# A change to a kernel

A Trainium2 kernel in Tile. Each change is traced through the code before it is run; then its result is given, and at the end why.

## The inputs

From the reference program:

~~~python
kernel_name = 'mk_conv_preact_d2_conv_nhwc96_29db72'
~~~

The reference program's inputs, by name, type and shape:

~~~text
x: float32 [1, 64, 64, 96]
L0_conv_in_proj_w: float32 [96, 384]
L0_conv_conv_w: float32 [192, 1, 3, 3]
L0_conv_conv_b: float32 [192]
L0_conv_x_proj_w: float32 [192, 38]
L0_conv_dt_proj_w: float32 [6, 192]
L0_conv_dt_proj_b: float32 [192]
L0_conv_A_log: float32 [192, 16]
L0_conv_D_skip: float32 [192]
L0_conv_out_proj_w: float32 [192, 96]
L0_conv_ln_g: float32 [192]
L0_conv_ln_b: float32 [192]
L1_conv_W_in: float32 [384, 96]
L1_conv_conv_w: float32 [192, 3]
L1_conv_conv_b: float32 [192]
L1_conv_W_x: float32 [38, 192]
L1_conv_W_dt: float32 [192, 6]
L1_conv_b_dt: float32 [192]
L1_conv_A_log: float32 [192, 16]
L1_conv_D: float32 [192]
L1_conv_W_out: float32 [96, 192]
~~~

## The kernel

This version passes the check below. Lines that stand in the diff are not repeated here, as marked.

~~~python
from contextlib import ExitStack
import numpy as np
import concourse.bass as bass
import concourse.tile as tile
from concourse import mybir
from concourse._compat import with_exitstack
from concourse.masks import make_identity
F32 = mybir.dt.float32
AF = mybir.ActivationFunctionType
ALU = mybir.AluOpType
PSUM = bass.MemoryType.PSUM
DRAM = bass.MemoryType.DRAM
H = W = 64
L = H * W
C = 96
DI = 192
NS = 16
R = 6
E = R + 2 * NS
P = 128
HALF = DI - P
GRP = 3
NB = 512
NCH = L // NB
CH = 1024
NSC = L // CH
GN_EPS = 1e-5
LN_EPS = 1e-5
UNITS = ([(n,) for n in range(NS)], [(n, n + NS // 2) for n in range(NS // 2)])
A_COL = (0, NS)
CB, DTB, DSK, LNG, LNB, ALOG = 0, 2, 4, 6, 8, 10
NVEC = ALOG + NS + NS // 2
def _log1p_coefficients(degree=9):
    cheb, poly = np.polynomial.chebyshev, np.polynomial.polynomial
    nodes = np.cos((np.arange(degree + 1) + 0.5) * np.pi / (degree + 1))
    at = (nodes + 1) / 2
    in_x = cheb.cheb2poly(cheb.chebfit(nodes, np.log1p(at) / at, degree))
    out = np.zeros(1)
    for a in in_x[::-1]:
# ... lines 40 to 45 stand in the diff
def group_norm_scale(nc, sb, ps, grp, stats, name):
    mv = sb.tile([C, 2], F32, name=f"mv_{name}")
    nc.vector.bn_aggr(mv, stats)
    mean, dev, rstd = (sb.tile([C, 1], F32, name=f"{x}_{name}") for x in ("mean", "dev", "rstd"))
    p0 = ps.tile([C, 1], F32, tag="gn", name=f"gn0_{name}")
    nc.tensor.matmul(p0, grp, mv[:, 0:1], start=True, stop=True)
    nc.vector.tensor_scalar(mean, p0, 1.0 / GRP, None, ALU.mult)
    nc.vector.tensor_sub(dev, mv[:, 0:1], mean)
    nc.vector.scalar_tensor_tensor(dev, dev, dev, mv[:, 1:2], ALU.mult, ALU.add)
    p1 = ps.tile([C, 1], F32, tag="gn", name=f"gn1_{name}")
    nc.tensor.matmul(p1, grp, dev, start=True, stop=True)
    nc.vector.tensor_scalar(rstd, p1, 1.0 / GRP, GN_EPS, ALU.mult, ALU.add)
    nc.scalar.activation(rstd, rstd, AF.Sqrt)
    nc.vector.reciprocal(rstd, rstd)
    return mean, rstd
def load_layer(nc, sb, vec, w_z, w_x, dt_w, w_out, name):
    lay = {}
    lay["vec"] = sb.tile([P, NVEC], F32, name=f"vec_{name}")
    nc.sync.dma_start(lay["vec"], vec)
    lay["A"] = sb.tile([P, NVEC - ALOG], F32, name=f"A_{name}")
    nc.scalar.activation(lay["A"], lay["vec"][:, ALOG:], AF.Exp)
    nc.vector.tensor_scalar(lay["A"], lay["A"], -1.0, None, ALU.mult)
    lay["w_z"] = sb.tile([C, 2, P], F32, name=f"wz_{name}")
    nc.scalar.dma_start(lay["w_z"], w_z)
    lay["dt_w"] = sb.tile([R, 2, P], F32, name=f"dtw_{name}")
    nc.scalar.dma_start(lay["dt_w"], dt_w)
    for key, src, n in (("w_x", w_x, E), ("w_out", w_out, C)):
        lay[key] = [
            sb.tile([P, n], F32, name=f"{key}0_{name}"),
            sb.tile([HALF, n], F32, name=f"{key}1_{name}"),
        ]
        nc.sync.dma_start(lay[key][0], src[0:P])
        nc.sync.dma_start(lay[key][1], src[P:DI])
    return lay
def over_inner(nc, out, w, rhs0, rhs1):
    nc.tensor.matmul(out, w[0], rhs0, start=True, stop=False)
    nc.tensor.matmul(out, w[1], rhs1, start=False, stop=True)
def conv_in(nc, lay, u, sb, ps, w_in, conv_w, taps, shifted, dbl, name):
    wi = sb.tile([C, 2 * P], F32, name=f"wi_{name}")
    nc.sync.dma_start(wi, w_in)
    cw = sb.tile([C, taps, 2 * P], F32, name=f"cw_{name}")
    nc.scalar.dma_start(
        cw.rearrange("p k d -> p (k d)"),
        conv_w.rearrange("o k d -> o (k d)").to_broadcast([C, taps * 2 * P]),
    )
    for k in range(taps):
        nc.vector.tensor_mul(cw[:, k, :], cw[:, k, :], wi)
    for c in range(NCH):
        col = bass.ts(c, NB)
        for t in range(2):
            pc = ps.tile([P, NB], F32, tag="conv", bufs=3, name=f"pc_{name}_{c}_{t}")
            for k in range(taps):
                nc.tensor.matmul(
                    pc, cw[:, k, t * P : (t + 1) * P], shifted(c, k),
                    start=(k == 0), stop=(k == taps - 1),
                )
            nc.scalar.activation(
                u[:, t, col], pc, AF.Silu, bias=lay["vec"][:, CB + t : CB + t + 1]
            )
        pd = ps.tile([E, NB], F32, tag="dbl", bufs=2, name=f"pd_{name}_{c}")
        over_inner(nc, pd, lay["w_x"], u[:, 0, col], u[0:HALF, 1, col])
        nc.vector.tensor_copy(dbl[:, col], pd)
def make_dt(nc, tc, lay, t, dt, dbl_dram, name):
    bias = lay["vec"][:, DTB + t : DTB + t + 1]
    with tc.tile_pool(name=f"dt_{name}", bufs=2) as sb, tc.tile_pool(
        name=f"dtp_{name}", bufs=2, space=PSUM
    ) as ps:
        for c in range(NCH):
            col = bass.ts(c, NB)
            low = sb.tile([R, NB], F32, tag="low", name=f"low_{name}_{c}")
            nc.sync.dma_start(low, dbl_dram[0:R, col])
            pv = ps.tile([P, NB], F32, tag="pv", name=f"pv_{name}_{c}")
            nc.tensor.matmul(pv, lay["dt_w"][:, t, :], low, start=True, stop=True)
            e = sb.tile([P, NB], F32, tag="e", name=f"e_{name}_{c}")
            nc.scalar.activation(e, pv, AF.Abs, bias=bias)
            nc.scalar.activation(e, e, AF.Exp, scale=-1.0)
            nc.vector.tensor_scalar(dt[:, col], pv, bias, 0.0, ALU.add, ALU.max)
            p = sb.tile([P, NB], F32, tag="p", name=f"p_{name}_{c}")
            nc.vector.tensor_scalar(p, e, LOG1P[-1], None, ALU.mult)
            for a in LOG1P[-2::-1]:
                nc.vector.scalar_tensor_tensor(p, p, a, e, ALU.add, ALU.mult)
            nc.vector.tensor_add(dt[:, col], dt[:, col], p)
def load_states(nc, out, dbl_dram, first, states, c):
    share = P // len(states)
    for i, n in enumerate(states):
        row = dbl_dram[first + n : first + n + 1, bass.ts(c, CH)]
        nc.sync.dma_start(out[i * share : (i + 1) * share, :], row.to_broadcast([share, CH]))
def scan_tile(nc, lay, t, dt, w, gates, dbl_dram, fold, gate_bias, y, pools, name):
    units = UNITS[t]
    for ui, states in enumerate(units):
        a = lay["A"][:, A_COL[t] + ui : A_COL[t] + ui + 1]
        tag = f"{name}_{ui}"
        b, cc, da = [], [], []
        for c in range(NSC):
            b.append(pools["B"].tile([P, CH], F32, tag="B", name=f"B_{tag}_{c}"))
            load_states(nc, b[c], dbl_dram, R, states, c)
            cc.append(pools["C"].tile([P, CH], F32, tag="C", name=f"C_{tag}_{c}"))
            load_states(nc, cc[c], dbl_dram, R + NS, states, c)
            da.append(pools["dA"].tile([P, CH], F32, tag="dA", name=f"dA_{tag}_{c}"))
            nc.scalar.activation(da[c], dt[:, bass.ts(c, CH)], AF.Exp, scale=a)
        for gi, (backward, cum) in enumerate(gates):
            start = ui == 0 and gi == 0
            stop = ui == len(units) - 1 and gi == len(gates) - 1
            carry = 0.0
            for c in range(NSC)[:: -1 if backward else 1]:
                col = bass.ts(c, CH)
                if gi == 0:
                    nc.vector.tensor_mul(b[c], b[c], w[:, col])
                if cum is None:
                    f, into = b[c], b[c]
                else:
                    into = pools["g"].tile([P, CH], F32, tag="g", name=f"g_{tag}_{gi}_{c}")
                    nc.scalar.activation(into, cum[:, col], AF.Sigmoid, scale=a, bias=gate_bias)
                    nc.vector.tensor_mul(into, into, b[c])
                    f = into
                h = pools["h"].tile([P, CH], F32, tag="h", name=f"h_{tag}_{gi}_{c}")
                if backward:
                    nc.vector.tensor_tensor_scan(
                        reverse(h), reverse(da[c]), reverse(f), carry, ALU.mult, ALU.add
                    )
                    carry = h[:, 0:1]
                else:
                    nc.vector.tensor_tensor_scan(h, da[c], f, carry, ALU.mult, ALU.add)
                    carry = h[:, CH - 1 : CH]
                nc.vector.tensor_mul(into, h, cc[c])
                for k in range(CH // NB):
                    nc.tensor.matmul(
# ... lines 173 to 218 stand in the diff
            eng.dma_start(
# ... lines 220 to 237 stand in the diff
                pad[:, 1 + c * rows : 1 + (c + 1) * rows, 1 : W + 1],
# ... lines 239 to 247 stand in the diff
        nc.sync.dma_start(dbl_rows, dbl)
        dblc = sb.tile([E, L], F32, name="dblc")
        nc.vector.tensor_copy(
            dblc.rearrange("p (w h) -> p w h", h=H), dbl.rearrange("p (h w) -> p w h", w=W)
        )
        nc.scalar.dma_start(dbl_cols, dblc)
    for t in range(2):
        with tc.tile_pool(name=f"seq{t}", bufs=5) as seq:
            def seq_tile(name):
# ... lines 257 to 281 stand in the diff
                        to.rearrange("p (w h) -> p w h", h=H), of.rearrange("p (h w) -> p w h", w=W)
                    )
# ... lines 284 to 310 stand in the diff
            over_inner(nc, pm, mones, u[:, 0, col], u[0:HALF, 1, col])
            sq = sb.tile([P, 2, NB], F32, tag="sq", name=f"sq_{c}")
            for t in range(2):
                nc.vector.tensor_sub(u[:, t, col], u[:, t, col], pm)
                nc.scalar.activation(sq[:, t, :], u[:, t, col], AF.Square)
# ... lines 316 to 322 stand in the diff
                    u[:, t, col], u[:, t, col], gsc[t], sd, ALU.mult, ALU.mult
                )
        for c in range(NCH):
            col = bass.ts(c, NB)
            xc = sb.tile([C, NB], F32, tag="xc", name=f"xc_{c}")
            nc.sync.dma_start(xc, xT_dram[:, col])
            xn = sb.tile([C, NB], F32, tag="xn", name=f"xn_{c}")
# ... lines 330 to 348 stand in the diff
                pad1[:, 2 + c * NB : 2 + (c + 1) * NB], x1[:, bass.ts(c, NB)],
                mean1, rstd1, ALU.subtract, ALU.mult,
# ... lines 351 to 364 stand in the diff
                pools = {
                    k: st.enter_context(tc.tile_pool(name=f"{k}1_{t}", bufs=n))
                    for k, n in (("B", 6), ("C", 6), ("dA", 6), ("h", 3))
                }
# ... lines 369 to 380 stand in the diff
        for c in range(NCH):
            col = bass.ts(c, NB)
# ... lines 383 to 406 stand in the diff
    columns = [_tiles(v).reshape(2, P).T for v in (conv_b, dt_b, d, g, b)]
    low, high = a_log[P:, : NS // 2], a_log[P:, NS // 2 :]
    return np.concatenate([*columns, a_log[:P], np.concatenate([low, high])], axis=1)
def kernel(**inputs):
    import concourse.bacc as _bacc
    from concourse.bass_utils import run_bass_kernel_spmd as _run
    i = {k: np.asarray(v) for k, v in inputs.items()}
    l0 = {k[len("L0_conv_") :]: v for k, v in i.items() if k.startswith("L0_conv_")}
    l1 = {k[len("L1_conv_") :]: v for k, v in i.items() if k.startswith("L1_conv_")}
    w_in1 = l1["W_in"].T
    none = l1["D"]
    arrays = {
        "x": i["x"].reshape(L, C),
        "w_in0": _tiles(l0["in_proj_w"][:, :DI]),
        "w_z0": _tiles(l0["in_proj_w"][:, DI:]).reshape(C, 2, P),
        "cw0": _tiles(l0["conv_w"].reshape(DI, 9).T)[None],
        "w_x0": l0["x_proj_w"],
        "dt_w0": _tiles(l0["dt_proj_w"]).reshape(R, 2, P),
        "w_out0": l0["out_proj_w"],
        "vec0": _vectors(
            l0["conv_b"], l0["dt_proj_b"], l0["D_skip"], l0["ln_g"], l0["ln_b"], l0["A_log"]
        ),
        "w_in1": _tiles(w_in1[:, :DI]),
        "w_z1": _tiles(w_in1[:, DI:]).reshape(C, 2, P),
        "cw1": _tiles(l1["conv_w"].T)[None],
        "w_x1": l1["W_x"].T,
        "dt_w1": _tiles(l1["W_dt"].T).reshape(R, 2, P),
        "w_out1": l1["W_out"].T,
        "vec1": _vectors(l1["conv_b"], l1["b_dt"], l1["D"], none, none, l1["A_log"]),
    }
    arrays = {k: np.ascontiguousarray(v) for k, v in arrays.items()}
    nc = _bacc.Bacc("TRN2", target_bir_lowering=False, num_devices=1)
    args = [
        nc.dram_tensor(f"in_{k}", v.shape, mybir.dt.from_np(v.dtype), kind="ExternalInput").ap()
        for k, v in arrays.items()
    ]
    args.append(nc.dram_tensor("out_0", (L, C), F32, kind="ExternalOutput").ap())
    with tile.TileContext(nc) as tc:
        tile_kernel(tc, *args)
    r = _run(nc, [{f"in_{k}": v for k, v in arrays.items()}], core_ids=[0])
    return r.results[0]["out_0"].reshape(i["x"].shape)
~~~

## The check

Each version is built for the chip and then run in the instruction-level simulator with its race detector on. The run must end, and the outputs must be finite and agree with the reference within bounds. A version can fail by a data race, a semaphore race, a deadlock, NaN or inf, wrong values, a read of memory that it has not written, or a refusal by the build. The simulator fills memory that was never written with NaN and refuses most reads of bytes that still belong to an earlier tile. Tile gives a tile its slot at its first write; tiles of one tag take their slots in the order in which the code first writes them, while other ready work may be reordered; a deadlock over slots is found when the kernel is built.

## Change 1, to the kernel above

~~~diff
--- before.py
+++ after.py
@@ -40,6 +40,32 @@
         out = poly.polyadd(poly.polymul(out, [-1.0, 2.0]), [a])
     return [float(a) for a in out]
 LOG1P = _log1p_coefficients()
+WCLASS = ((0, 1, 160), (1, 2, 80), (2, 4, 56), (4, 16, 32))
+DIRS = 4
+WT = 192
+WIN = WCLASS[0][2]
+GONE = -105.0
+def _log1p_quadratics(degree=8):
+    cheb, poly = np.polynomial.chebyshev, np.polynomial.polynomial
+    nodes = np.cos((np.arange(degree + 1) + 0.5) * np.pi / (degree + 1))
+    at = (nodes + 1) / 2
+    in_x = cheb.cheb2poly(cheb.chebfit(nodes, np.log1p(at) / at, degree))
+    p = np.zeros(1)
+    for a in in_x[::-1]:
+        p = poly.polyadd(poly.polymul(p, [-1.0, 2.0]), [a])
+    roots = [z for z in poly.polyroots(p) if z.imag > 0]
+    assert len(roots) == degree // 2
+    return float(p[-1]), [(-float(z.real), float(z.imag) ** 2) for z in roots]
+LOG1P_S, LOG1P_Q = _log1p_quadratics()
+def free(ap, *dims, at=0):
+    return bass.AP(ap.tensor, ap.offset + at, [list(ap.ap[0]), *(list(d) for d in dims)])
+def window_classes(t):
+    found, at = [], 0
+    for lo, hi, steps in WCLASS:
+        hi = min(hi, NS // (1 + t))
+        found.append((lo, hi - lo, steps, at))
+        at += (hi - lo) * DIRS * steps
+    return found, at
 def reverse(ap):
     part, (step, n) = ap.ap
     return bass.AP(ap.tensor, ap.offset + (n - 1) * step, [list(part), [-step, n]])
@@ -173,46 +199,14 @@
                         y[:, c * CH + k * NB : c * CH + (k + 1) * NB],
                         fold[t], into[:, bass.ts(k, NB)], start=start, stop=stop,
                     )
-@with_exitstack
-def tile_kernel(
-    ctx: ExitStack, tc: tile.TileContext, x, w_in0, w_z0, cw0, w_x0, dt_w0, w_out0, vec0,
-    w_in1, w_z1, cw1, w_x1, dt_w1, w_out1, vec1, out,
-):
-    nc = tc.nc
-    const = ctx.enter_context(tc.tile_pool(name="const", bufs=1))
-    dram = ctx.enter_context(tc.tile_pool(name="dram", bufs=1, space=DRAM))
-    inner = ctx.enter_context(tc.tile_pool(name="inner", bufs=1))
-    ident = const.tile([P, P], F32, name="ident")
-    make_identity(nc, ident)
-    both = const.tile([P, P], F32, name="both")
-    nc.vector.tensor_copy(both, ident)
-    nc.vector.tensor_add(both[:, 0:HALF], both[:, 0:HALF], ident[:, HALF:P])
-    nc.vector.tensor_copy(both[:, HALF:P], both[:, 0:HALF])
-    fold = (ident, both)
-    grp = const.tile([C, C], F32, name="grp")
-    nc.gpsimd.memset(grp, 1.0)
-    for sign, base in ((1, 0), (-1, GRP - 1)):
-        nc.gpsimd.affine_select(
-            out=grp, in_=grp, compare_op=ALU.is_ge, fill=0.0, base=base,
-            pattern=[[-GRP * sign, C // GRP], [0, GRP]], channel_multiplier=sign,
-        )
-    ones = const.tile([P, P], F32, name="ones")
-    nc.gpsimd.memset(ones, 1.0)
-    gate_bias = const.tile([P, 1], F32, name="gate_bias")
-    nc.gpsimd.memset(gate_bias, -float(np.log(np.float64(np.float32(1e-12)))))
-    ln_eps = const.tile([P, 1], F32, name="ln_eps")
-    nc.gpsimd.memset(ln_eps, LN_EPS)
-    lay0 = load_layer(nc, const, vec0, w_z0, w_x0, dt_w0, w_out0, "0")
-    lay1 = load_layer(nc, const, vec1, w_z1, w_x1, dt_w1, w_out1, "1")
-    d4 = const.tile([P, 2], F32, name="d4")
-    nc.vector.tensor_scalar(d4, lay0["vec"][:, DSK : DSK + 2], 4.0, None, ALU.mult)
-    xT_dram = dram.tile([C, L], F32, name="xT_dram")
-    dbl_rows = dram.tile([E, L], F32, name="dbl_rows")
-    dbl_cols = dram.tile([E, L], F32, name="dbl_cols")
-    dbl_1 = dram.tile([E, L], F32, name="dbl_1")
-    u = inner.tile([P, 2, L], F32, tag="u", name="u0")
-    with tc.tile_pool(name="a", bufs=1) as sb, tc.tile_pool(name="ap", bufs=1, space=PSUM) as ps:
-        xt = sb.tile([P, L // P, C], F32, name="xt")
+def layer0_front(nc, tc, out, keep, k, x, xT_dram, name):
+    pad = out.tile([C, H + 2, W + 2], F32, name=f"pad{name}")
+    nc.gpsimd.memset(pad, 0.0)
+    norm = keep.tile([C, 2], F32, name=f"norm0{name}")
+    with tc.tile_pool(name=f"front{name}", bufs=1) as sb, tc.tile_pool(
+        name=f"frontp{name}", bufs=1, space=PSUM
+    ) as ps:
+        xt = sb.tile([P, L // P, C], F32, name=f"xt{name}")
         for q in range(4):
             n = L // P // 4
             eng = nc.sync if q % 2 == 0 else nc.scalar
@@ -220,18 +214,16 @@
                 xt[:, q * n : (q + 1) * n, :],
                 x[q * n * P : (q + 1) * n * P].rearrange("(c p) d -> p c d", p=P),
             )
-        xT = sb.tile([C, L], F32, name="xT")
-        stats = sb.tile([C, NCH, nc.vector.BN_STATS_DIM], F32, name="stats0")
+        xT = sb.tile([C, L], F32, name=f"xT{name}")
+        stats = sb.tile([C, NCH, nc.vector.BN_STATS_DIM], F32, name=f"stats0{name}")
         for c in range(NCH):
-            pt = ps.tile([C, NB], F32, tag="tr", bufs=2, name=f"pt_{c}")
-            for k in range(NB // P):
-                nc.tensor.transpose(pt[:, bass.ts(k, P)], xt[:, c * (NB // P) + k, :], ident)
+            pt = ps.tile([C, NB], F32, tag="tr", bufs=2, name=f"pt{name}_{c}")
+            for j in range(NB // P):
+                nc.tensor.transpose(pt[:, bass.ts(j, P)], xt[:, c * (NB // P) + j, :], k["ident"])
             nc.scalar.copy(xT[:, bass.ts(c, NB)], pt)
             nc.vector.bn_stats(stats[:, c, :], xT[:, bass.ts(c, NB)])
         nc.sync.dma_start(xT_dram, xT)
-        mean0, rstd0 = group_norm_scale(nc, const, ps, grp, stats, "0")
-        pad = sb.tile([C, H + 2, W + 2], F32, name="pad")
-        nc.gpsimd.memset(pad, 0.0)
+        mean0, rstd0 = group_norm_scale(nc, sb, ps, k["grp"], stats, f"0{name}")
         rows = NB // W
         for c in range(NCH):
             nc.vector.tensor_scalar(
@@ -239,9 +231,217 @@
                 xT[:, bass.ts(c, NB)].rearrange("p (h w) -> p h w", w=W),
                 mean0, rstd0, ALU.subtract, ALU.mult,
             )
+        nc.vector.tensor_copy(norm[:, 0:1], mean0)
+        nc.vector.tensor_copy(norm[:, 1:2], rstd0)
+    return pad, (norm[:, 0:1], norm[:, 1:2])
+def tap_weights(nc, sb, w_in, conv_w, taps, name):
+    wi = sb.tile([C, 2 * P], F32, name=f"wi_{name}")
+    nc.sync.dma_start(wi, w_in)
+    cw = sb.tile([C, taps, 2 * P], F32, name=f"cw_{name}")
+    nc.scalar.dma_start(
+        cw.rearrange("p k d -> p (k d)"),
+        conv_w.rearrange("o k d -> o (k d)").to_broadcast([C, taps * 2 * P]),
+    )
+    for j in range(taps):
+        nc.vector.tensor_mul(cw[:, j, :], cw[:, j, :], wi)
+    return cw
+def softplus(nc, sb, dt, pv, bias, k, shape, name):
+    e, acc, q = (sb.tile([P, *shape], F32, tag=f"sp{n}", name=f"sp{n}_{name}") for n in "eaq")
+    nc.scalar.activation(e, pv, AF.Abs, bias=bias)
+    nc.scalar.activation(e, e, AF.Exp, scale=-1.0)
+    nc.scalar.activation(dt, pv, AF.Relu, bias=bias)
+    of = e
+    for i, (_, b) in enumerate(LOG1P_Q):
+        if i:
+            q = sb.tile([P, *shape], F32, tag="spq", name=f"spq_{name}_{i}")
+        nc.scalar.activation(q, e, AF.Square, bias=k["quad"][:, i : i + 1])
+        nc.vector.scalar_tensor_tensor(acc, q, b, of, ALU.add, ALU.mult)
+        of = acc
+    nc.vector.scalar_tensor_tensor(dt, acc, LOG1P_S, dt, ALU.mult, ALU.add)
+def windows(nc, tc, k, lay, uw, v, dram, flag):
+    dblw_dram = dram.tile([E, DIRS, WT], F32, name="dblw_dram")
+    classes = [window_classes(t) for t in range(2)]
+    n_col = classes[0][1]
+    rows_dram = dram.tile([2, 2, n_col], F32, name="rows_dram")
+    with tc.tile_pool(name="win", bufs=1) as sb, tc.tile_pool(
+        name="winp", bufs=1, space=PSUM
+    ) as ps:
+        dblw = sb.tile([E, DIRS, WT], F32, name="dblw")
+        for h in range(2):
+            pd = ps.tile([E, 2, WT], F32, tag="wp", bufs=2, name=f"pdw_{h}")
+            for t in range(2):
+                nc.tensor.matmul(
+                    pd, lay["w_x"][t], uw[0 : P if t == 0 else HALF, t, 2 * h : 2 * h + 2, :],
+                    start=(t == 0), stop=(t == 1),
+                )
+            nc.scalar.copy(dblw[:, 2 * h : 2 * h + 2, :], pd)
+        nc.sync.dma_start(dblw_dram, dblw)
+        for part in range(2):
+            for shift, (found, _) in ((0, classes[0]), (NS // 2, classes[1])):
+                for first, n, steps, at in found:
+                    row = R + part * NS + shift + first
+                    nc.sync.dma_start(
+                        rows_dram[part, shift // 8, at : at + n * DIRS * steps].rearrange(
+                            "(n d s) -> n d s", d=DIRS, s=steps
+                        ),
+                        dblw_dram[row : row + n, :, 0:steps],
+                    )
+        for t in range(2):
+            found, n_col = classes[t]
+            flat = {}
+            for part, key in enumerate("BC"):
+                flat[key] = sb.tile([P, n_col], F32, name=f"w{key}_{t}")
+                for i in range(1 + t):
+                    share = P // (1 + t)
+                    nc.sync.dma_start(
+                        flat[key][i * share : (i + 1) * share, :],
+                        rows_dram[part, i : i + 1, 0:n_col].to_broadcast([share, n_col]),
+                    )
+            dt = sb.tile([P, DIRS, WIN], F32, name=f"wdt_{t}")
+            bias = lay["vec"][:, DTB + t : DTB + t + 1]
+            for h in range(2):
+                two = slice(2 * h, 2 * h + 2)
+                pv = ps.tile([P, 2, WIN], F32, tag="wp", bufs=2, name=f"pvw_{t}_{h}")
+                nc.tensor.matmul(
+                    pv, lay["dt_w"][:, t, :], dblw[0:R, two, 0:WIN], start=True, stop=True
+                )
+                softplus(nc, sb, dt[:, two, :], pv, bias, k, (2, WIN), f"w{t}{h}")
+            w = sb.tile([P, DIRS, WIN], F32, name=f"ww_{t}")
+            nc.vector.tensor_mul(w, dt, uw[:, t, :, 0:WIN])
+            cum = sb.tile([P, DIRS, WIN], F32, name=f"wcum_{t}")
+            nc.vector.tensor_tensor_scan(
+                free(cum, (1, DIRS * WIN)), free(k["within"], (1, DIRS * WIN)),
+                free(dt, (1, DIRS * WIN)), 0.0, ALU.mult, ALU.add,
+            )
+            da, g = (sb.tile([P, n_col], F32, tag=f"w{n}", name=f"w{n}_{t}") for n in ("da", "g"))
+            ends = sb.tile([P, NS // (1 + t), DIRS], F32, name=f"ends_{t}")
+            for func in (AF.Exp, AF.Sigmoid):
+                for first, n, steps, at in found:
+                    for i in range(n):
+                        a = lay["A"][:, A_COL[t] + first + i : A_COL[t] + first + i + 1]
+                        dims = (steps, DIRS), (1, steps)
+                        at_i = at + i * DIRS * steps
+                        if func == AF.Exp:
+                            nc.scalar.activation(
+                                free(da, *dims, at=at_i), dt[:, :, 0:steps], func, scale=a
+                            )
+                        else:
+                            nc.scalar.activation(
+                                free(g, *dims, at=at_i), cum[:, :, 0:steps], func,
+                                scale=a, bias=k["gate_bias"],
+                            )
+            for first, n, steps, at in found:
+                nc.vector.tensor_tensor(
+                    ends[:, first : first + n, :],
+                    free(lay["A"], (1, n), (0, DIRS), at=A_COL[t] + first),
+                    free(cum, (0, n), (WIN, DIRS), at=steps - 1), ALU.mult,
+                )
+                some = free(flat["B"], (DIRS * steps, n), (steps, DIRS), (1, steps), at=at)
+                nc.vector.tensor_tensor(
+                    some, some, free(w, (0, n), (WIN, DIRS), (1, steps)), ALU.mult
+                )
+                nc.gpsimd.memset(free(da, (steps, n * DIRS), at=at), 0.0)
+            nc.vector.tensor_mul(g, g, flat["B"])
+            h = flat["B"]
+            nc.vector.tensor_tensor_scan(h, da, g, 0.0, ALU.mult, ALU.add)
+            nc.vector.tensor_mul(g, h, flat["C"])
+            y = sb.tile([P, DIRS, WT], F32, name=f"wy_{t}")
+            nc.gpsimd.memset(y, 0.0)
+            for ci, (first, n, steps, at) in enumerate(found):
+                part = y[:, :, 0:steps]
+                if n == 1:
+                    nc.vector.tensor_add(part, part, free(g, (steps, DIRS), (1, steps), at=at))
+                    continue
+                total = sb.tile([P, DIRS, steps], F32, name=f"wsum_{t}_{ci}")
+                nc.vector.tensor_reduce(
+                    free(total, (1, DIRS * steps)),
+                    free(g, (1, DIRS * steps), (DIRS * steps, n), at=at),
+                    mybir.AxisListType.X, ALU.add,
+                )
+                nc.vector.tensor_add(part, part, total)
+            if t == 1:
+                both = y
+                y = sb.tile([P, DIRS, WT], F32, name="wy_both")
+                for h in range(2):
+                    py = ps.tile([P, 2, WT], F32, tag="wp", bufs=2, name=f"pyw_{h}")
+                    nc.tensor.matmul(
+                        py, k["fold"][1], both[:, 2 * h : 2 * h + 2, :], start=True, stop=True
+                    )
+                    nc.scalar.copy(y[:, 2 * h : 2 * h + 2, :], py)
+            at = t * L
+            for d in range(DIRS):
+                if d < 2:
+                    dims = ((-1, WT),) if d else ((1, WT),)
+                    src = free(y, (1, WT), at=d * WT)
+                else:
+                    s = -1 if d == 3 else 1
+                    dims = (s, WT // H), (s * W, H)
+                    src = free(y, (H, WT // H), (1, H), at=d * WT)
+                to = free(v, *dims, at=at + (L - 1 if d % 2 else 0))
+                nc.vector.tensor_add(to, to, src)
+            worst = sb.tile([P, 1], F32, name=f"worst_{t}")
+            nc.vector.tensor_reduce(
+                worst, free(ends, (1, NS // (1 + t) * DIRS)), mybir.AxisListType.X, ALU.max
+            )
+            if t == 0:
+                worst0 = worst
+        nc.vector.tensor_max(worst, worst, worst0)
+        pf = ps.tile([1, P], F32, tag="wp", bufs=2, name="pflag")
+        nc.tensor.transpose(pf, worst, k["ident"])
+        most = sb.tile([1, 1], F32, name="most")
+        nc.vector.tensor_reduce(most, pf, mybir.AxisListType.X, ALU.max)
+        nc.vector.tensor_scalar(flag, most, GONE, None, ALU.is_gt)
+def layer0_short(nc, tc, k, lay, x, w_in, conv_w, v, xT_dram, dram, keep, flag):
+    with tc.tile_pool(name="a", bufs=1) as sb, tc.tile_pool(name="ap", bufs=1, space=PSUM) as ps:
+        pad, norm = layer0_front(nc, tc, sb, keep, k, x, xT_dram, "")
+        cw = tap_weights(nc, sb, w_in, conv_w, 9, "0")
+        uw = sb.tile([P, 2, DIRS, WT], F32, name="uw")
+        rows, side = NB // W, WT // H
+        for t in range(2):
+            bias = lay["vec"][:, CB + t : CB + t + 1]
+            pe = ps.tile([P, 2, H, side], F32, tag="conv", bufs=3, name=f"pe_{t}")
+            for j in range(9):
+                nc.tensor.matmul(
+                    pe, cw[:, j, t * P : (t + 1) * P],
+                    free(pad, (W - side, 2), (W + 2, H), (1, side), at=j // 3 * (W + 2) + j % 3),
+                    start=(j == 0), stop=(j == 8),
+                )
+            for d in (2, 3):
+                s = -1 if d == 3 else 1
+                at = 2 * H * side - 1 if d == 3 else 0
+                nc.scalar.activation(
+                    uw[:, t, d, :].rearrange("p (w h) -> p w h", h=H),
+                    free(pe, (s, side), (s * side, H), at=at), AF.Silu, bias=bias,
+                )
+        for c in (0, NCH - 1, *range(1, NCH - 1)):
+            col = bass.ts(c, NB)
+            for t in range(2):
+                pc = ps.tile([P, NB], F32, tag="conv", bufs=3, name=f"pc_0_{c}_{t}")
+                for j in range(9):
+                    nc.tensor.matmul(
+                        pc, cw[:, j, t * P : (t + 1) * P],
+                        pad[:, c * rows + j // 3 : (c + 1) * rows + j // 3, j % 3 : j % 3 + W],
+                        start=(j == 0), stop=(j == 8),
+                    )
+                u = sb.tile([P, NB], F32, tag="u", bufs=3, name=f"u_0_{c}_{t}")
+                nc.scalar.activation(u, pc, AF.Silu, bias=lay["vec"][:, CB + t : CB + t + 1])
+                if c == 0:
+                    nc.gpsimd.tensor_copy(uw[:, t, 0, :], u[:, 0:WT])
+                if c == NCH - 1:
+                    nc.gpsimd.tensor_copy(uw[:, t, 1, :], reverse(u[:, NB - WT : NB]))
+                nc.vector.tensor_scalar(v[:, t, col], u, k["d4"][:, t : t + 1], None, ALU.mult)
+            if c == NCH - 1:
+                windows(nc, tc, k, lay, uw, v, dram, flag)
+    return norm
+def layer0_general(nc, tc, k, lay, x, w_in, conv_w, u, xT_dram, dram, keep):
+    dbl_rows = dram.tile([E, L], F32, name="dbl_rows")
+    dbl_cols = dram.tile([E, L], F32, name="dbl_cols")
+    with tc.tile_pool(name="a", bufs=1) as sb, tc.tile_pool(name="ap", bufs=1, space=PSUM) as ps:
+        pad, norm = layer0_front(nc, tc, sb, keep, k, x, xT_dram, "g")
+        rows = NB // W
         dbl = sb.tile([E, L], F32, name="dbl0")
         conv_in(
-            nc, lay0, u, sb, ps, w_in0, cw0, 9,
+            nc, lay, u, sb, ps, w_in, conv_w, 9,
             lambda c, k: pad[:, c * rows + k // 3 : (c + 1) * rows + k // 3, k % 3 : k % 3 + W],
             dbl, "0",
         )
@@ -257,25 +457,25 @@
                 return seq.tile([P, L], F32, tag="seq", name=f"{name}_{t}")
             def cumulate(dt, name):
                 cf, cb = seq_tile(f"cf{name}"), seq_tile(f"cb{name}")
-                one = ones[:, 0:1].to_broadcast([P, L])
+                one = k["ones"][:, 0:1].to_broadcast([P, L])
                 nc.vector.tensor_tensor_scan(cf, one, dt, 0.0, ALU.mult, ALU.add)
                 nc.vector.tensor_tensor_scan(
                     reverse(cb), one, reverse(dt), 0.0, ALU.mult, ALU.add
                 )
                 return [(False, cf), (True, cb)]
             dt = seq_tile("dt")
-            make_dt(nc, tc, lay0, t, dt, dbl_rows, f"0_{t}")
+            make_dt(nc, tc, lay, t, dt, dbl_rows, f"g0_{t}")
             w = seq_tile("w")
             nc.vector.tensor_mul(w, dt, u[:, t, :])
             gates = cumulate(dt, "r")
             with ExitStack() as st:
                 pools = {
                     k: st.enter_context(tc.tile_pool(name=f"{k}_{t}", bufs=n))
-                    for k, n in (("B", 5), ("C", 5), ("dA", 6), ("g", 3), ("h", 2))
+                    for k, n in (("B", 4), ("C", 4), ("dA", 4), ("g", 2), ("h", 2))
                 }
                 yp = st.enter_context(tc.tile_pool(name=f"y_{t}", bufs=1, space=PSUM))
                 y = yp.tile([P, L], F32, tag="y", name=f"yr_{t}")
-                scan_tile(nc, lay0, t, dt, w, gates, dbl_rows, fold, gate_bias, y, pools, f"r{t}")
+                scan_tile(nc, lay, t, dt, w, gates, dbl_rows, k["fold"], k["gate_bias"], y, pools, f"r{t}")
                 dtc, wc = seq_tile("dtc"), seq_tile("wc")
                 for to, of in ((dtc, dt), (wc, w)):
                     nc.scalar.copy(
@@ -284,27 +484,23 @@
                 for c in range(NCH):
                     col = bass.ts(c, NB)
                     nc.vector.scalar_tensor_tensor(
-                        u[:, t, col], u[:, t, col], d4[:, t : t + 1], y[:, col], ALU.mult, ALU.add
+                        u[:, t, col], u[:, t, col], k["d4"][:, t : t + 1], y[:, col], ALU.mult, ALU.add
                     )
                 gates = cumulate(dtc, "c")
                 y = yp.tile([P, L], F32, tag="y", name=f"yc_{t}")
-                scan_tile(nc, lay0, t, dtc, wc, gates, dbl_cols, fold, gate_bias, y, pools, f"c{t}")
+                scan_tile(nc, lay, t, dtc, wc, gates, dbl_cols, k["fold"], k["gate_bias"], y, pools, f"c{t}")
                 for c in range(NCH):
                     nw = NB // H
                     view = u[:, t, :].rearrange("p (h w) -> p w h", w=W)[:, bass.ts(c, nw), :]
                     nc.vector.tensor_add(
                         view, view, y[:, bass.ts(c, NB)].rearrange("p (w h) -> p w h", h=H)
                     )
-    res = ctx.enter_context(tc.tile_pool(name="res", bufs=1))
-    x1 = res.tile([C, L], F32, name="x1")
-    pad1 = res.tile([C, L + 2], F32, name="pad1")
-    stats = res.tile([C, NCH, nc.vector.BN_STATS_DIM], F32, name="stats1")
+    return norm
+def layer0_out(nc, tc, k, lay, u, mean0, rstd0, xT_dram, x1, stats):
     with tc.tile_pool(name="e", bufs=2) as sb, tc.tile_pool(name="ep", bufs=2, space=PSUM) as ps:
-        gsc = [lay0["vec"][:, LNG + t : LNG + t + 1] for t in range(2)]
-        bsc = [lay0["vec"][:, LNB + t : LNB + t + 1] for t in range(2)]
-        mones = [const.tile([P, P], F32, name="mones")]
-        nc.vector.tensor_scalar(mones[0], ones, 1.0 / DI, None, ALU.mult)
-        mones.append(mones[0][0:HALF, :])
+        gsc = [lay["vec"][:, LNG + t : LNG + t + 1] for t in range(2)]
+        bsc = [lay["vec"][:, LNB + t : LNB + t + 1] for t in range(2)]
+        mones = k["mones"]
         for c in range(NCH):
             col = bass.ts(c, NB)
             pm = ps.tile([P, NB], F32, tag="pm", name=f"pm_{c}")
@@ -316,7 +512,7 @@
             pq = ps.tile([P, NB], F32, tag="pq", name=f"pq_{c}")
             over_inner(nc, pq, mones, sq[:, 0, :], sq[0:HALF, 1, :])
             sd = sb.tile([P, NB], F32, tag="sd", name=f"sd_{c}")
-            nc.scalar.activation(sd, pq, AF.Sqrt, bias=ln_eps)
+            nc.scalar.activation(sd, pq, AF.Sqrt, bias=k["ln_eps"])
             nc.vector.reciprocal(sd, sd)
             for t in range(2):
                 nc.vector.scalar_tensor_tensor(
@@ -330,19 +526,19 @@
             nc.vector.tensor_scalar(xn, xc, mean0, rstd0, ALU.subtract, ALU.mult)
             for t in range(2):
                 pz = ps.tile([P, NB], F32, tag="pz", name=f"pz0_{c}_{t}")
-                nc.tensor.matmul(pz, lay0["w_z"][:, t, :], xn, start=True, stop=True)
+                nc.tensor.matmul(pz, lay["w_z"][:, t, :], xn, start=True, stop=True)
                 sz = sb.tile([P, NB], F32, tag="sz", name=f"sz0_{c}_{t}")
                 nc.scalar.activation(sz, pz, AF.Silu)
                 nc.vector.scalar_tensor_tensor(
                     u[:, t, col], u[:, t, col], bsc[t], sz, ALU.add, ALU.mult
                 )
             po = ps.tile([C, NB], F32, tag="po", name=f"po0_{c}")
-            over_inner(nc, po, lay0["w_out"], u[:, 0, col], u[0:HALF, 1, col])
+            over_inner(nc, po, lay["w_out"], u[:, 0, col], u[0:HALF, 1, col])
             nc.vector.tensor_add(x1[:, col], po, xc)
             nc.vector.bn_stats(stats[:, c, :], x1[:, col])
-    u = inner.tile([P, 2, L], F32, tag="u", name="u1")
+def layer1(nc, tc, k, lay, w_in, conv_w, u, x1, pad1, stats, dbl_1, out):
     with tc.tile_pool(name="f", bufs=1) as sb, tc.tile_pool(name="fp", bufs=1, space=PSUM) as ps:
-        mean1, rstd1 = group_norm_scale(nc, const, ps, grp, stats, "1")
+        mean1, rstd1 = group_norm_scale(nc, sb, ps, k["grp"], stats, "1")
         nc.gpsimd.memset(pad1[:, 0:2], 0.0)
         for c in range(NCH):
             nc.vector.tensor_scalar(
@@ -351,14 +547,14 @@
             )
         dbl = sb.tile([E, L], F32, name="dbl1")
         conv_in(
-            nc, lay1, u, sb, ps, w_in1, cw1, 3,
+            nc, lay, u, sb, ps, w_in, conv_w, 3,
             lambda c, k: pad1[:, c * NB + k : (c + 1) * NB + k], dbl, "1",
         )
         nc.sync.dma_start(dbl_1, dbl)
     for t in range(2):
         with tc.tile_pool(name=f"seq1{t}", bufs=1) as seq:
             dt = seq.tile([P, L], F32, name=f"dt1_{t}")
-            make_dt(nc, tc, lay1, t, dt, dbl_1, f"1_{t}")
+            make_dt(nc, tc, lay, t, dt, dbl_1, f"1_{t}")
             w = seq.tile([P, L], F32, name=f"w1_{t}")
             nc.vector.tensor_mul(w, dt, u[:, t, :])
             with ExitStack() as st:
@@ -369,12 +565,12 @@
                 yp = st.enter_context(tc.tile_pool(name=f"y1_{t}", bufs=1, space=PSUM))
                 y = yp.tile([P, L], F32, tag="y", name=f"y1_{t}")
                 scan_tile(
-                    nc, lay1, t, dt, w, [(False, None)], dbl_1, fold, None, y, pools, f"s{t}"
+                    nc, lay, t, dt, w, [(False, None)], dbl_1, k["fold"], None, y, pools, f"s{t}"
                 )
                 for c in range(NCH):
                     col = bass.ts(c, NB)
                     nc.vector.scalar_tensor_tensor(
-                        u[:, t, col], u[:, t, col], lay1["vec"][:, DSK + t : DSK + t + 1],
+                        u[:, t, col], u[:, t, col], lay["vec"][:, DSK + t : DSK + t + 1],
                         y[:, col], ALU.mult, ALU.add,
                     )
     with tc.tile_pool(name="g", bufs=2) as sb, tc.tile_pool(name="gp", bufs=2, space=PSUM) as ps:
@@ -383,24 +579,93 @@
             for t in range(2):
                 pz = ps.tile([P, NB], F32, tag="pz", name=f"pz1_{c}_{t}")
                 nc.tensor.matmul(
-                    pz, lay1["w_z"][:, t, :], pad1[:, 2 + c * NB : 2 + (c + 1) * NB],
+                    pz, lay["w_z"][:, t, :], pad1[:, 2 + c * NB : 2 + (c + 1) * NB],
                     start=True, stop=True,
                 )
                 sz = sb.tile([P, NB], F32, tag="sz", name=f"sz1_{c}_{t}")
                 nc.scalar.activation(sz, pz, AF.Silu)
                 nc.vector.tensor_mul(u[:, t, col], u[:, t, col], sz)
             po = ps.tile([P, NB // P, C], F32, tag="po", name=f"po1_{c}")
-            for k in range(NB // P):
-                tok = slice(c * NB + k * P, c * NB + (k + 1) * P)
+            for j in range(NB // P):
+                tok = slice(c * NB + j * P, c * NB + (j + 1) * P)
                 for i, (lhsT, rhs) in enumerate((
-                    (u[:, 0, tok], lay1["w_out"][0]),
-                    (u[0:HALF, 1, tok], lay1["w_out"][1]),
-                    (x1[:, tok], ident[0:C, 0:C]),
+                    (u[:, 0, tok], lay["w_out"][0]),
+                    (u[0:HALF, 1, tok], lay["w_out"][1]),
+                    (x1[:, tok], k["ident"][0:C, 0:C]),
                 )):
-                    nc.tensor.matmul(po[:, k, :], lhsT, rhs, start=(i == 0), stop=(i == 2))
+                    nc.tensor.matmul(po[:, j, :], lhsT, rhs, start=(i == 0), stop=(i == 2))
             ob = sb.tile([P, NB // P, C], F32, tag="ob", name=f"ob_{c}")
             nc.scalar.copy(ob, po)
             nc.sync.dma_start(out[col].rearrange("(k p) d -> p k d", p=P), ob)
+@with_exitstack
+def tile_kernel(
+    ctx: ExitStack, tc: tile.TileContext, x, w_in0, w_z0, cw0, w_x0, dt_w0, w_out0, vec0,
+    w_in1, w_z1, cw1, w_x1, dt_w1, w_out1, vec1, out,
+):
+    nc = tc.nc
+    const = ctx.enter_context(tc.tile_pool(name="const", bufs=1))
+    dram = ctx.enter_context(tc.tile_pool(name="dram", bufs=1, space=DRAM))
+    k = {}
+    k["ident"] = ident = const.tile([P, P], F32, name="ident")
+    make_identity(nc, ident)
+    both = const.tile([P, P], F32, name="both")
+    nc.vector.tensor_copy(both, ident)
+    nc.vector.tensor_add(both[:, 0:HALF], both[:, 0:HALF], ident[:, HALF:P])
+    nc.vector.tensor_copy(both[:, HALF:P], both[:, 0:HALF])
+    k["fold"] = (ident, both)
+    k["grp"] = grp = const.tile([C, C], F32, name="grp")
+    nc.gpsimd.memset(grp, 1.0)
+    for sign, base in ((1, 0), (-1, GRP - 1)):
+        nc.gpsimd.affine_select(
+            out=grp, in_=grp, compare_op=ALU.is_ge, fill=0.0, base=base,
+            pattern=[[-GRP * sign, C // GRP], [0, GRP]], channel_multiplier=sign,
+        )
+    k["ones"] = const.tile([P, P], F32, name="ones")
+    nc.gpsimd.memset(k["ones"], 1.0)
+    mones = const.tile([P, P], F32, name="mones")
+    nc.gpsimd.memset(mones, 1.0 / DI)
+    k["mones"] = (mones, mones[0:HALF, :])
+    k["gate_bias"] = const.tile([P, 1], F32, name="gate_bias")
+    nc.gpsimd.memset(k["gate_bias"], -float(np.log(np.float64(np.float32(1e-12)))))
+    k["ln_eps"] = const.tile([P, 1], F32, name="ln_eps")
+    nc.gpsimd.memset(k["ln_eps"], LN_EPS)
+    k["quad"] = const.tile([P, len(LOG1P_Q)], F32, name="quad")
+    for i, (a, _) in enumerate(LOG1P_Q):
+        nc.gpsimd.memset(k["quad"][:, i : i + 1], a)
+    k["within"] = const.tile([P, DIRS, WIN], F32, name="within")
+    nc.gpsimd.memset(k["within"], 1.0)
+    nc.gpsimd.memset(k["within"][:, :, 0:1], 0.0)
+    lay0 = load_layer(nc, const, vec0, w_z0, w_x0, dt_w0, w_out0, "0")
+    lay1 = load_layer(nc, const, vec1, w_z1, w_x1, dt_w1, w_out1, "1")
+    k["d4"] = const.tile([P, 2], F32, name="d4")
+    nc.vector.tensor_scalar(k["d4"], lay0["vec"][:, DSK : DSK + 2], 4.0, None, ALU.mult)
+    xT_dram = dram.tile([C, L], F32, name="xT_dram")
+    dbl_1 = dram.tile([E, L], F32, name="dbl_1")
+    flag = const.tile([1, 1], mybir.dt.int32, name="flag")
+    flag_dram = dram.tile([1, 1], mybir.dt.int32, name="flag_dram")
+    def run(general):
+        g = "g" if general else ""
+        with tc.tile_pool(name=f"res{g}", bufs=1) as res:
+            u = res.tile([P, 2, L], F32, name=f"u{g}")
+            if general:
+                norm = layer0_general(
+                    nc, tc, k, lay0, x, w_in0, cw0, u, xT_dram, dram, res
+                )
+            else:
+                norm = layer0_short(
+                    nc, tc, k, lay0, x, w_in0, cw0, u, xT_dram, dram, res, flag
+                )
+                nc.sync.dma_start(flag_dram, flag)
+            with tc.tile_pool(name=f"one{g}", bufs=1) as one:
+                x1 = one.tile([C, L], F32, name=f"x1{g}")
+                pad1 = one.tile([C, L + 2], F32, name=f"pad1{g}")
+                stats = one.tile([C, NCH, nc.vector.BN_STATS_DIM], F32, name=f"stats1{g}")
+                layer0_out(nc, tc, k, lay0, u, *norm, xT_dram, x1, stats)
+                layer1(nc, tc, k, lay1, w_in1, cw1, u, x1, pad1, stats, dbl_1, out)
+    run(False)
+    open_gates = nc.values_load(flag_dram, min_val=0, max_val=1)
+    with tc.If(open_gates > 0):
+        run(True)
 def _tiles(a):
     return np.concatenate([a[..., :P], a[..., P:], a[..., P:]], axis=-1)
 def _vectors(conv_b, dt_b, d, g, b, a_log):
~~~

### Trace

1. The diff, hunk by hunk.
 - Constants: `WCLASS`, `DIRS`=4, `WT`=192, `WIN`=160, the quadratics, and the helpers `free` and `window_classes`.
 - Hunk 2: `layer0_front` holds the load, transpose, group norm and `pad`, with pools `front` and `frontp`.
 - Hunk 3: `tap_weights`, `softplus`, `windows` (pools `win` and `winp`, tag `wp`, DRAM `dblw_dram` and `rows_dram`), `layer0_short` (tags `conv` and `u`, tiles `uw` and `v`) and the head of `layer0_general`.
 - Hunks 4-5: the general scan takes `k[...]`; pools shrink to B 4, C 4, dA 4, g 2, h 2.
 - Hunks 6-11: `layer0_out` and `layer1` become functions.
 - Last hunk: `tile_kernel` builds `k`, runs the short path, loads `flag_dram`, then runs `run(True)` under `tc.If`.

2. Classes. For t=0: 1·4·160=640, 1·4·80=320, 2·4·56=448, 12·4·32=1536, so `n_col`=2944 (11776 B). For t=1 the last class has n=4, giving 1920. The offsets 0, 640, 960 and 1408 match in both, so `rows_dram[part, 0:1, 0:1920]` holds states 0..7 and row 1 holds states 8..15. The row formula `R + part * NS + shift + first` agrees with this, and every column later read is written.

3. Does `softplus` lose `q` with one slot? Each new `spq` tile is first written after the previous one's only reader is issued in program order, so the slot can be released. The algebra is e·∏((e−re)²+im²)·S + relu, with `quad` holding −re. It matches log1p.

4. PSUM. `pd`, `pyw`: 2·192·4=1536 B. `pv`: 1280 B. `pe`: 2·64·3·4=1536 B. Each fits one 2 KiB bank. `ap` holds 3 banks and `winp` 2, with `frontp` closed by then. The Trainium skill states one matmul output must fit one bank, and each does.

5. Space. General scan: `u` 32 KiB, `seq` 80 KiB, 16 tiles of 4 KiB = 64 KiB, and constants near 10 KiB, about 186 KiB. Layer 1: 32+32+32+84 plus constants, near 190 KiB. Both stay clear of roughly 208 KiB. The short path with `win` (about 62 KiB of B, C, da, g, about 15 KiB of dt, w, cum, and small tiles) is lower.

6. Who writes `uw`? Directions 2 and 3 come from `pe` before the loop. Direction 0 comes at `if c == 0`, and direction 1 at `if c == NCH - 1`, both for t=0 and t=1 before `windows` is called. Every element of `uw` is written first.

7. Who writes `v`? `v` is `u = res.tile([P, 2, L], ...)`. Its base writer is `nc.vector.tensor_scalar(v[:, t, col], u, k["d4"]...)`, once per chunk. The loop is `for c in (0, NCH - 1, *range(1, NCH - 1))`.
 - Trip 1: c=0 writes columns 0..511 for both t.
 - Trip 2: c=7 writes columns 3584..4095, then `if c == NCH - 1: windows(...)` runs inside the loop.
 - Trips 3 to 8: c=1..6 write columns 512..3583.

8. What does `windows` touch in `v`? The line is `nc.vector.tensor_add(to, to, src)`.
 - d=0: `free(v, (1, 192))`, columns 0..191, inside chunk 0, written.
 - d=1: 4095 down to 3904, inside chunk 7, written.
 - d=2: dims `(1, 3), (64, 64)`, offset t·L: column w+64h for w=0..2 and h=0..63. h=0..7 falls in chunk 0, h=56..63 in chunk 7, and h=8..55 in columns 512..3522, chunks 1..6.
 - d=3: 4095−w−64h, the same spread over all eight chunks.
 So 48 of the 64 rows are read from columns no instruction has written yet.

9. Could an earlier write or a reordering close this? No memset of `v` is printed. `res` opens after `const`, and both stay open, so no earlier pool of scratch is seen to have used those bytes. The `front`, `win` and `a` tiles live in other pools open together with `res`. Tile derives dependencies from program order, so the writes of chunks 1..6 follow the add as later writers of the same bytes and cannot be moved before it. The add therefore meets the never-written fill on every schedule.

10. What follows afterwards? `tensor_scalar` on c=1..6 overwrites those columns, which removes the NaN but also drops the column-direction contributions in rows 8..55. Even with the read tolerated, `v` would be finite and wrong there. `worst` and the flag come from `ends`, so they do not depend on `v`; a general run under `tc.If` would come only after the short path has made the bad read.

11. Other places. `y` in `windows` is memset to 0 before its adds. `cum` resets per direction since `within[:, :, 0:1]` is 0, and `da` is zeroed at segment starts, so state does not leak. `pf` is `[1, 128]` from a `[128, 1]` transpose. The comprehension name `k` in `pools = {k: ...}` is local to it, so the dictionary `k` survives. `dblw_dram` and `rows_dram` are Tile DRAM tiles, whose write and read are tracked.

12. Weighing. The build meets no size or engine rule broken in the printed lines. The details of `values_load` on a DRAM tile are not visible here. The first certain fault is the d=2 add for t=0, which reads `v` columns 512 and up before chunks 1..6 exist. Wrong values would be the second consequence, and NaN on the way is the same event seen later. The forecast is a read of never-written memory.

Verdict before the run: it reads memory that it has not written, or goes out of bounds (chance of passing: 4 in 100).

### Result

The version read memory that it had not written, or went out of bounds.

~~~text
RuntimeError: Attempt to read data for sbuf tensor u_132 (id: 33) accessed memory that's partially uninitialized
~~~

## Trying a fix

Steps 7 and 8 found it: `u_132` is likely the tile passed as `v`, and the message's partially uninitialized bytes are chunks 1..6. The repair must put every base write before the adds; calling `windows` after the loop does so and also preserves the column sums.

~~~diff
--- before.py
+++ after.py
@@ -431,6 +431,5 @@
                     nc.gpsimd.tensor_copy(uw[:, t, 1, :], reverse(u[:, NB - WT : NB]))
                 nc.vector.tensor_scalar(v[:, t, col], u, k["d4"][:, t : t + 1], None, ALU.mult)
-            if c == NCH - 1:
-                windows(nc, tc, k, lay, uw, v, dram, flag)
+        windows(nc, tc, k, lay, uw, v, dram, flag)
     return norm
 def layer0_general(nc, tc, k, lay, x, w_in, conv_w, u, xT_dram, dram, keep):
~~~

All sixteen base writes of `v` now precede the strided adds, so neither the read nor the later overwriting remains. The pools still nest inside `a` and `ap`, with 3 + 2 PSUM banks and unchanged SBUF. The edge chunks still come first. What remains is what the first fault may have hidden: the accuracy of the truncated windows, and the ordering around `values_load`, whose build-time form was already accepted. Chance of passing: 84 in 100.

The patched version passed the check.

The run confirms that the read is gone and that the outputs stay within the check's bounds on its inputs; the patched version was not run on a chip. The patch cures the fault. In code order it gives up starting the windows ahead of chunks 1..6. Deferring only the adds into `v` until after the loop would have kept that place, with `y` moved to a pool that outlives `win`. Whether the guarded `run(True)` executed is not shown. If it did, it rewrote `out`, so the pass does not by itself show that the truncated windows are accurate enough.

## Why change 1 failed

The rule that a read must follow a write comes from the message and the check; the order of the writes comes from the code.

Before the change, `conv_in` wrote every chunk of `u` before any scan, and the column-direction add came after that, so no strided view could meet an unwritten column or be overwritten by a base value.

By the code, a chip running the failing version would lose, in the short path, the column-direction sums that chunks 1..6 overwrite. Unless the guarded `run(True)` then rewrote `out`, it would give finite wrong values (not run).

The trace in hindsight. Steps 7 and 8 decided it: the chunk order 0, 7, 1..6 set against the columns the d=2 add touches. Recounted, 48 of 64 rows and columns 512..3522 hold.

Step 1 is false in "Hunk 3: `tap_weights`": those functions stand in the fourth hunk; the third only edits `layer0_front`. Its "Hunk 2" is too narrow: `layer0_front` begins in the second hunk, but its edits to the transposes and the group norm stand in the third, and it ends in the fourth. Its "Hunks 4-5" is false as well: the general scan takes `k[...]` in the fifth and sixth hunks, and the pools shrink in the fifth.

The first result settles that the build accepted the version, `values_load` included, and that the run reached the bad read. Step 10's second fault, the overwritten sums, is absent from the patched version, since `windows` is called after the loop's last write of `v`. Step 9 rested on printed lines for the missing earlier write of `v`.

To carry over. When a loop's chunk order is changed so that a consumer can run early inside it, list the columns already written at that trip and compare them with every strided or reversed access of the consumer, in-place adds included, and check which later writes overwrite its result.
